# A change to a kernel

A Trainium2 kernel in raw Bass. Each change is traced through the code before it is run; then its result is given, and at the end why.

## The inputs

From the reference program:

~~~python
kernel_name = 'mk_vit_tower_d2_tok_img768_r4_24424e'
~~~

The reference program's inputs, by name, type and shape:

~~~text
x: float32 [64, 3, 64, 64]
L0_tok_ln_gamma: float32 [3840]
L0_tok_ln_beta: float32 [3840]
L0_tok_w: float32 [3840, 192]
L0_tok_b: float32 [192]
L0_attn_w_qkv: float32 [192, 576]
L0_attn_b_qkv: float32 [576]
L0_attn_scale: float32 [12]
L0_attn_w_proj: float32 [192, 192]
L0_attn_b_proj: float32 [192]
L0_ffn_gumbel_weights: float32 [3]
L0_ffn_n1l_g: float32 [192]
L0_ffn_n1l_b: float32 [192]
L0_ffn_n1s_g: float32 [192]
L0_ffn_n1s_b: float32 [192]
L0_ffn_w_qkv: float32 [192, 576]
L0_ffn_w_proj: float32 [192, 192]
L0_ffn_b_proj: float32 [192]
L0_ffn_n2l_g: float32 [192]
L0_ffn_n2l_b: float32 [192]
L0_ffn_n2s_g: float32 [192]
L0_ffn_n2s_b: float32 [192]
L0_ffn_w_fc1: float32 [192, 768]
L0_ffn_b_fc1: float32 [768]
L0_ffn_w_fc2: float32 [768, 192]
L0_ffn_b_fc2: float32 [192]
L1_attn_W_attn: float32 [576, 192]
L1_attn_W_out: float32 [192, 192]
L1_attn_lambda_q1: float32 [8]
L1_attn_lambda_k1: float32 [8]
L1_attn_lambda_q2: float32 [8]
L1_attn_lambda_k2: float32 [8]
L1_ffn_Wg: float32 [192, 4]
L1_ffn_bg: float32 [4]
L1_ffn_We: float32 [4, 192, 8]
L1_ffn_be: float32 [4, 8]
L1_ffn_W1: float32 [4, 8, 192, 768]
L1_ffn_b1: float32 [4, 8, 768]
L1_ffn_W2: float32 [4, 8, 768, 192]
L1_ffn_b2: float32 [4, 8, 192]
~~~

## The kernel

This version passes the check below. Parts that the changes do not touch are left out, as marked.

~~~python
from contextlib import ExitStack
import numpy as np
import concourse.bass as bass
from concourse import mybir
from concourse.alu_op_type import AluOpType as ALU
ACT = mybir.ActivationFunctionType
F32 = mybir.dt.float32
U32 = mybir.dt.uint32
I32 = mybir.dt.int32
F16 = mybir.dt.float16
AX_X = mybir.AxisListType.X
P = 128
# ... lines 13 to 18 left out
D = 192
# ... lines 20 to 26 left out
HID = 768
MC = HID // P
# ... lines 29 to 33 left out
BETAS, SQUARES, SQUARES_AT = 4, (5, 7), 256
NPATCH = PATCH * PATCH * NSH * NCH
KEEP = (D, D // 2, D // 3)
G, E, KG, KE = 4, 8, 2, 4
NE = G * E
EPS_LN, EPS_GATE = 1e-5, 1e-6
LAMBDA_INIT = 0.8 - 0.6 * float(np.exp(-0.3 * 12))
KSEL = KG * KE
# ... lines 42 to 47 stand in the diff
ROWN = D + NE
MAXT = KSEL * T + NE
GROUPS = ((0, 4), (4, 8))
WEIGH = 4
FIRST = 16
CELL = E * E + E
PACK, PACKED = 3, (NE + 1) // 3
NEG = -1.0e30
def tower_order():
    return [
        ("tok", "T", 0), ("pixels", "T", (0, 6)), ("ln", "A", 0), ("put", "A", 0), ("xT", "A", 0), ("pixels", "T", (6, 8)), ("qk", "A", (0, 0)),
# ... lines 59 to 85 left out
        ("cT", "R", 1), ("rows", "R", (4, 8)), ("begin", "R", 1), ("table", "R", 0),
    ]
def pixel_layout():
# ... lines 89 to 91 left out
    rows = np.full((NSH, FC * FP), -1, np.int64)
    for f, (c, i, j) in enumerate(order):
        for v, (di, dj) in enumerate(moves):
# ... lines 95 to 98 left out
def attended(n, s):
    return tuple(4 * n + s - d if 0 <= s - d < 4 else None for d in range(3))
# ... lines 101 to 107 left out
def vit_tower(nc, a, out):
    ctx = ExitStack()
    with ctx:
        def sb(name, shape, dtype=F32):
            return ctx.enter_context(nc.sbuf_tensor(name, shape, dtype))
        normed_rows = nc.dram_tensor("normed_rows", (TOK + P, ROWN), F32, kind="Internal").ap()
        sems = {}
        def sem(name):
            if name not in sems:
                sems[name] = ctx.enter_context(nc.semaphore(name))
            return sems[name]
        ident = sb("ident", [P, P])
# ... lines 120 to 135 left out
        b1_sb = sb("b1_sb", [P, MC])
# ... lines 137 to 142 left out
        weights["D"] = sb("wqkvD", [HC, 2, 3 * D])
        wout = {L: sb(f"wout{L}", [HC, 2, D]) for L in "ABS"}
        wout["D"] = sb("woutD", [P, 2, D])
# ... lines 146 to 194 left out
        at = [0]
        def view(parts, n):
            v = arena[0:parts, at[0]:at[0] + n]
            at[0] += n
            return v
# ... lines 200 to 209 left out
        at[0] = 0
# ... lines 211 to 216 left out
        behind_heads = at[0]
        qbd, prob, spread_v, qk = [], [], [], []
        for n in range(2):
            at[0] = n * behind_heads
# ... lines 221 to 224 left out
            if n == 0:
                hT_large = view(P, MC * HALF).rearrange("p (m t) -> p m t", m=MC)
                assert at[0] <= behind_heads
        ptbd = [view(P, H * P).rearrange("p (h b i) -> p h b i", h=H, b=TB) for _ in range(3)]
        behind_attention = at[0]
        at[0] = behind_heads
        hT = [view(P, MC * HALF).rearrange("p (m t) -> p m t", m=MC) for _ in range(3)] + [hT_large]
        at[0] = behind_heads
# ... lines 233 to 237 left out
        earlier = view(P, (T + 1) * NE).rearrange("p (t e) -> p t e", t=T + 1)
# ... lines 239 to 244 left out
        tilecmp = view(P, NE * (T - 1)).rearrange("p (e k) -> p e k", e=NE)
        cT = view(NE, T * P).rearrange("p (t x) -> p t x", t=T)
        y = view(P, T * D).rearrange("p (t d) -> p t d", t=T)
        xrow = view(P, T * ROWN).rearrange("p (t n) -> p t n", t=T)
        padrow = view(P, ROWN)
        assert max(at[0], behind_attention) <= 24320
        at[0] = 0
        mo_hT = view(P, MC * P).rearrange("p (m t) -> p m t", m=MC)
        mo_stage = view(P, STAGE * ROWN)
        mo_gates = view(P, 4 * NE)
        mo_x = view(P, 2 * P)
        mo_xT = view(P, 2 * P).rearrange("p (k t) -> p k t", k=2)
        mo_res = view(P, 2 * D)
        mo_new = view(P, 4 * D)
        mo_w1 = [w1_space[:, 0:W1N], wab[:, 0:W1N]] + [view(P, W1N) for _ in range(2)]
        mo_w2 = [w2_space[:], w2small[:, 0:W2N]] + [view(P, W2N) for _ in range(2)]
        assert at[0] <= behind_heads
        gparts = {}
        gat = 0
        for which, r_, n_ in (("G", 4, G), ("E", 4 * G, E)):
            for part, size in (("sel", r_ * n_), ("d", r_ * n_), ("mx", r_)):
                v = gwork[:, gat:gat + size]
                gparts[which, part] = v.rearrange("p (r e) -> p r e", e=n_) if part != "mx" else v
# ... lines 268 to 270 left out
        bank = [ctx.enter_context(nc.psum_tensor(f"bank{i}", [P, 512], F32)) for i in range(8)]
        full = [sem(f"bank{i}_full") for i in range(8)]
        free = [sem(f"bank{i}_free") for i in range(8)]
        uses, used = {}, [0] * 8
        turn, by_turn = {}, []
        def use(b, *key):
            uses[key] = (b, used[b])
            used[b] += 1
        def claim(*key):
            b, k = uses[key]
            if k:
                nc.tensor.wait_ge(free[b], k)
            return bank[b]
        def filled(eng, *key):
            b, k = uses[key]
            eng.wait_ge(full[b], k + 1)
            return bank[b]
        def was_read(eng, *key):
            b, k = uses[key]
            eng.wait_ge(free[b], k + 1)
        def full_of(*key):
            return full[uses[key][0]]
        def free_of(*key):
            return free[uses[key][0]]
        ORDER = tower_order()
        def plan(step, L, n):
            if step == "tok" and n == 0:
                for t in range(T):
                    use(t, "tok", t)
            elif step == "xT":
                for k in range(2):
                    use((k if n == 0 or L != "D" else 2 if n < 4 else 0), L, "xT", n, k)
            elif step == "qk":
                half, f = n
                for o in (f, 2 + f):
                    use(2 + o // 2, L, "qk", half, o)
            elif step == "V":
                for t in range(4 * n, 4 * n + 4):
                    use(t % 2, L, "V", t)
            elif step == "front":
                half, f = n
                use(2 + f, L, "score", half, f)
            elif step == "av":
                t, q, p = attended(*n)
                if t is not None:
                    turn[L, t] = len(by_turn)
                    by_turn.append((L, t))
                    use(4, L, "PT", t)
                if q is not None:
                    use(5 + turn[L, q] % 2, L, "oT", q)
                if p is not None:
                    use(7, L, "proj", p)
            elif step == "bias":
                use(7, "bias")
            elif step == "fc1":
                half, part, i = n
                for m in range(3 * part, 3 * part + 3):
                    use(m % 3, "fc1", i, m)
            elif step == "fc2":
                use(n % 3 if n < 4 else n % 2, "fc2", n)
            elif step == "heads_in":
                use(4 + n % 2, L, "qk", n)
                use(6, L, "V", n)
            elif step == "heads_out":
                use(7, L, "oT", n)
            elif step == "heads_proj":
                use(3, L, "proj", n)
            elif step == "norm":
                for q in range(*GROUPS[n]):
                    use(q % 2, "R", "xT", q)
                use(2, "logit", n)
            elif step == "places":
                use(4, "place", n)
            elif step == "counts":
# ... lines 345 to 351 stand in the diff
                for q in range(*GROUPS[n], 2):
                    use(1 + q // 2 % 2, "y0", q)
        for entry in ORDER:
            plan(*entry)
        use(3, "landed")
        moe_base = list(used)
        lots = {}
        def load(eng, lot, dst, src):
# ... lines 360 to 366 left out
        def load_expert(eng, u, e):
            one = bass.ds(e, 1)
            eng.dma_start(mo_w1[u], a["moe_w1"][one].rearrange("o p n -> p (o n)")).then_inc(sem(f"in_expert{u}"), 16)
            eng.dma_start(mo_w2[u], a["moe_w2"][one].rearrange("o p n -> p (o n)")).then_inc(sem(f"in_expert{u}"), 16)
        def expert_start(eng, e, least):
            return eng.value_load(starts[0:1, bass.ds(e, 1)], min_val=least, max_val=MAXT)
        block = ctx.enter_context(nc.Block())
        @block.sync
        def _(sp):
# ... lines 376 to 382 left out
            load(sp, "const", ident[:], a["ident"])
# ... lines 384 to 413 left out
            for g, (t0, t1) in enumerate(GROUPS):
# ... lines 415 to 423 left out
        def _(pool):
# ... lines 425 to 441 left out
            def gumbel():
# ... lines 443 to 456 left out
                for i in range(3):
                    nc.gpsimd.tensor_scalar(out=w2s[i][:], in0=w2[:, :, 0:KEEP[i]], scalar1=gum[:, i:i + 1], scalar2=None, op0=ALU.mult).then_inc(sem("small_weights"), 1)
# ... lines 459 to 469 left out
            def add_bias(L, n):
# ... lines 471 to 476 left out
                for t in range(4 * n, 4 * n + 4):
                    pool.wait_ge(sem(f"normed_{L}"), t + 1)
                    nc.gpsimd.tensor_tensor(out=res[:, t, :], in0=res[:, t, :], in1=by[:], op=ALU.add).then_inc(sem(f"biased_{L}"), 1)
            def weigh(t):
# ... lines 481 to 487 left out
                for b in range(0, H, H // WEIGH):
                    s = slice(b, b + H // WEIGH)
                    nc.gpsimd.tensor_tensor(out=o[:, s], in0=repeat(p[:, s], 3, HD), in1=repeat(v[:, s], 2, H), op=ALU.mult).then_inc(sem("D_weighed"), 1)
# ... lines 491 to 522 left out
            nc.gpsimd.tensor_tensor(out=packed[:, 1, :], in0=packed[:, 1, :], in1=packed[:, 0, :], op=ALU.add).then_inc(sem("starts_packed"), 1)
            pool.wait_ge(sem("padding_begun"), 16)
            for s in range(2):
                if s:
                    pool.wait_ge(sem("accumulated0"), 16)
                pool.indirect_dma_start(out=out, out_offset=bass.IndirectOffsetOnAxis(ap=number_u[:, 0:1], axis=0),
                                        in_=padrow[:, 0:D], in_offset=None, compute_op=ALU.add).then_inc(sem(f"accumulated{s}"), 16)
# ... lines 530 to 533 left out
            for n in range(4):
                if n:
                    pool.wait_ge(sem("rows_in"), 16 * n)
                if n >= STAGE:
                    pool.wait_ge(sem("rows_staged"), n - STAGE + 1)
                pool.indirect_dma_start(out=mo_stage[:, n % STAGE * ROWN:(n % STAGE + 1) * ROWN], out_offset=None, in_=normed_rows,
                                        in_offset=bass.IndirectOffsetOnAxis(ap=table_u[:, n:n + 1], axis=0)).then_inc(sem("rows_in"), 16)
            pool.wait_ge(sem("sums_begun"), 16 * T)
            pool.wait_ge(sem("landing_known"), 1)
            with pool.Fori(0, pairs) as pair:
                for s in range(2):
# ... lines 545 to 547 left out
                    added, result = pool.snap(pair * 16 + 16), pool.snap(i + 1)
                    pool.wait_ge(sem(f"accumulated{s}"), added)
# ... lines 550 to 554 left out
                    pool.indirect_dma_start(out=mo_stage[:, s * ROWN:(s + 1) * ROWN], out_offset=None, in_=normed_rows,
                                            in_offset=bass.IndirectOffsetOnAxis(ap=fetch_u[:, s:s + 1], axis=0)).then_inc(sem("rows_in"), 16)
# ... lines 557 to 560 left out
                    pool.indirect_dma_start(out=out, out_offset=bass.IndirectOffsetOnAxis(ap=number_u[:, s:s + 1], axis=0),
                                            in_=mo_res[:, s * D:(s + 1) * D], in_offset=None, compute_op=ALU.add).then_inc(sem(f"accumulated{s}"), 16)
            for s in range(2):
                pool.wait_ge(sem(f"accumulated{s}"), pool.snap(pairs * 16 + 16))
                pool.sem_inc(sem("adding"), 1)
            pool.wait_ge(sem("rows_in"), pool.snap(pairs * 32 + 64))
            pool.sem_inc(sem("fetching"), 1)
        @block.scalar
        def _(act):
# ... lines 570 to 573 left out
            def store_squares(n):
                act.wait_ge(sem("square_sums"), n + 1)
                nc.scalar.activation(square_rows[:, n * P:(n + 1) * P], bank[SQUARES[n]][:, SQUARES_AT:SQUARES_AT + P], ACT.Copy).then_inc(sem("square_rows"), 1)
# ... lines 577 to 581 left out
            nc.scalar.activation(beta_rows, bank[BETAS][:, 0:D], ACT.Copy, scale=1.0 / SQ).then_inc(sem("beta_rows"), 1)
# ... lines 583 to 705 left out
                    gate_exps(n)
                elif step_name == "rows":
                    number_rows(*n)
                elif step_name == "cT":
                    chosen_columns(*GROUPS[n])
                elif step_name == "begin":
                    sums_begin(*GROUPS[n])
# ... lines 713 to 725 stand in the diff
            first, end = expert_start(act, 0, 0), expert_start(act, 1, 1)
            for e in range(NE):
                after = expert_start(act, e + 2, 1) if e + 2 <= NE else None
                expert(e, first, end)
                first, end = end, after
        @block.vector
        def _(dve):
# ... lines 733 to 737 left out
            tt, ts, stt = nc.vector.tensor_tensor, nc.vector.tensor_scalar, nc.vector.scalar_tensor_tensor
            loaded(dve, "fold")
            nc.vector.tensor_copy(weff[:, :, D:D + 1], cnt.unsqueeze(2)).then_inc(sem("means_column"), 1)
            def beta_part(c):
                if c:
                    dve.wait_ge(sem("beta_step"), c)
                    ins = stt(out=betasum, in0=w5[:, c, ONPE, :], scalar=beta5[:, ONPE, c:c + 1], in1=betasum, op0=ALU.mult, op1=ALU.add)
                else:
                    ins = ts(out=betasum, in0=w5[:, c, ONPE, :], scalar1=beta5[:, ONPE, c:c + 1], scalar2=None, op0=ALU.mult)
                ins.then_inc(sem("beta_step"), 1)
            def fold_part(c):
                dve.wait_ge(sem("weff"), c + 1)
                if c:
                    dve.wait_ge(sem("fold_step"), c)
                    ins = tt(out=foldsum, in0=foldsum, in1=weff[:, c, 0:D], op=ALU.add)
# ... lines 753 to 755 left out
            for c in range(FC):
                dve.wait_ge(sem(f"in_filters{c}"), 16)
                ins = ts(out=weff[:, c, 0:D], in0=w5[:, c, 0, :], scalar1=gamma5[:, 0, c:c + 1], scalar2=None, op0=ALU.mult)
                for v in range(NSH):
                    if v:
                        ins = stt(out=weff[:, c, 0:D], in0=w5[:, c, v, :], scalar=gamma5[:, v, c:c + 1], in1=weff[:, c, 0:D], op0=ALU.mult, op1=ALU.add)
# ... lines 762 to 772 left out
            def tokenize(n):
                if n == 0:
                    filled(dve, "tok", 0)
                    filled(dve, "tok", 1)
                    nc.vector.tensor_copy(cbias[:], bank[0][:, 256:256 + D])
                    link(nc.vector.tensor_copy(colsum[:], bank[1][:, 256:256 + D]))
# ... lines 779 to 783 left out
                link(tt(out=tokst[:, s, 2:3], in0=tokst[:, s, 0:1], in1=tokst[:, s, 0:1], op=ALU.mult))
                link(tt(out=tokst[:, s, 2:3], in0=tokst[:, s, 1:2], in1=tokst[:, s, 2:3], op=ALU.subtract))
                ts(out=tokst[:, s, 2:3], in0=tokst[:, s, 2:3], scalar1=EPS_LN, scalar2=None, op0=ALU.add).then_inc(sem("tokvar"), 1)
                dve.wait_ge(sem("tokrstd"), n + 1)
                link(ts(out=tokst[:, s, 3:4], in0=tokst[:, s, 3:4], scalar1=-1.0, scalar2=None, op0=ALU.mult))
                for t in range(4 * n, 4 * n + 5):
                    if t < 4 * n + 4:
                        ps = bank[uses["tok", t][0]]
                        stt(out=tmpt[:, t % 2, :], in0=colsum[:], scalar=tokst[:, t, 0:1], in1=ps[:, 0:D], op0=ALU.mult, op1=ALU.subtract).then_inc(free_of("tok", t), 1)
                    if t > 4 * n:
                        q = t - 1
                        was_read(dve, "tok", q)
                        link(stt(out=h[:, q, :], in0=tmpt[:, q % 2, :], scalar=tokst[:, q, 3:4], in1=cbias[:], op0=ALU.mult, op1=ALU.add))
# ... lines 797 to 817 left out
            def layernorm(L, n):
                src, dst = STREAMS[L]
                dve.wait_ge(sem("ln_rstd"), ln[L, n])
                for t in range(*group(L, n)):
                    ts(out=dst[:, t, :], in0=src[:, t, :], scalar1=mv[:, t, 0:1], scalar2=rstd[:, t:t + 1],
                       op0=ALU.subtract, op1=ALU.mult).then_inc(sem(f"normed_{L}"), 1)
# ... lines 824 to 829 left out
            def softmax_front(L, n, f):
# ... lines 831 to 833 left out
                if L == "A":
                    stt(out=p, in0=sc, scalar=cols_sb[:, COL["scaleA"] + f:COL["scaleA"] + f + 1], in1=repeat(selfmask[:], 1, IB), op0=ALU.mult, op1=ALU.add).then_inc(free_of(L, "score", n, f), 1)
# ... lines 836 to 839 left out
            def softmax_back(L, n, f):
# ... lines 841 to 844 left out
                tt(out=p, in0=p, in1=repeat(srec[:, f, :], 2, NTOK), op=ALU.mult).then_inc(sem(f"{L}_probs"), 1)
            def attend(L, n, s):
                res = {"A": h, "B": z}[L]
                t, _, p = attended(n, s)
                if t is not None:
# ... lines 850 to 854 left out
                    tt(out=ptbd[k % 3], in0=repeat(src, 2, TB),
                       in1=repeat(repeat(blockmask[:], 1, H), 3, NTOK), op=ALU.mult).then_inc(free_of(L, "PT", t), 1)
                if p is not None:
                    dve.wait_ge(sem(f"biased_{L}"), p + 1)
                    ps = filled(dve, L, "proj", p)
                    tt(out=res[:, p, :], in0=ps[:, 0:D], in1=res[:, p, :], op=ALU.add).then_inc(free_of(L, "proj", p), 1)
            def add_ffn(t):
                dve.wait_ge(sem("biased_M"), t + 1)
                ps = filled(dve, "fc2", t)
                tt(out=z[:, t, :], in0=ps[:, 0:D], in1=z[:, t, :], op=ALU.add).then_inc(free_of("fc2", t), 1)
# ... lines 865 to 881 left out
            def choose_top(which, lg, R, n, k):
# ... lines 883 to 885 left out
                if which == "E":
                    cells = cmpa[:, 0:R * CELL]
                    flat = lg.rearrange("p r e -> p (r e)")
                    for w in (n // 2, n // 4, n // 8):
                        pairs = flat.rearrange("p (q s w) -> p q s w", s=2, w=w)
                        low, high = pairs[:, :, 0, :], pairs[:, :, 1, :]
# ... lines 892 to 914 left out
            def normalize_rows(n):
                dve.wait_ge(sem("ln_rstd"), ln["R", n])
                for t in range(*GROUPS[n]):
                    ts(out=xrow[:, t, 0:D], in0=h[:, t, :], scalar1=mv[:, t, 0:1], scalar2=rstd[:, t:t + 1],
                       op0=ALU.subtract, op1=ALU.mult).then_inc(sem("normed_R"), 1)
            def gates(g, t0, t1):
# ... lines 921 to 928 left out
                tt(out=lgE.rearrange("p (r g) e -> p r (g e)", r=R), in0=lg[:, :, G:G + NE], in1=repeat(route[:, G:G + NE], 1, R), op=ALU.add).then_inc(free_of("logit", g), 1)
# ... lines 930 to 943 left out
            def slots(g, t0, t1):
# ... lines 945 to 948 left out
                tt(out=mine, in0=place, in1=repeat(slot1[:], 1, R), op=ALU.add).then_inc(free_of("place", g), 1)
# ... lines 950 to 985 left out
            def number_tokens(part, c0, c1):
                ps = filled(dve, "table", part)
                link(ts(out=padding[:, c0:c1], in0=ps[:, 0:c1 - c0], scalar1=0.0, scalar2=numbers[:, 0:1], op0=ALU.is_equal, op1=ALU.mult))
                stt(out=table_u[:, c0:c1], in0=ps[:, 0:c1 - c0], scalar=float(TOK), in1=padding[:, c0:c1], op0=ALU.add, op1=ALU.add).then_inc(free_of("table", part), 1)
                was_read(dve, "table", part)
            def count_tiles():
# ... lines 992 to 997 left out
                link(nc.vector.tensor_tensor_scan(out=tiles_f[:, 2, :], data0=ones[:, 0:NE], data1=tiles_f[:, 1, :], initial=0.0, op0=ALU.mult, op1=ALU.add))
                link(nc.vector.tensor_copy(starts[:, 1:NE + 1], tiles_f[:, 2, :]))
                link(ts(out=odd, in0=starts[:, NE:NE + 1], scalar1=1, scalar2=None, op0=ALU.bitwise_and))
                link(stt(out=first_f[:, 0:NE], in0=tiles_f[:, 2, :], scalar=numbers[:, 0:1], in1=tiles_f[:, 1, :], op0=ALU.is_le, op1=ALU.mult))
                nc.vector.reduce_sum(first_f[:, NE:NE + 1], first_f[:, 0:NE], AX_X).then_inc(sem("first_tiles"), 1)
                link(tt(out=starts[:, NE:NE + 1], in0=starts[:, NE:NE + 1], in1=odd, op=ALU.add))
                link(ts(out=starts[:, NE + 1:NE + 2], in0=starts[:, NE:NE + 1], scalar1=1, scalar2=None, op0=ALU.logical_shift_right))
                nc.vector.memset(starts[:, 0:1], 0).then_inc(sem("table_ready"), 1)
            def head_scores(t):
# ... lines 1007 to 1011 left out
                tt(out=pr, in0=repeat(k, 1, H), in1=repeat(q, 2, H), op=ALU.mult).then_inc(free_of("D", "qk", t), 1)
# ... lines 1013 to 1018 left out
            def head_probs(q):
# ... lines 1020 to 1024 left out
                link(tt(out=mx, in0=mx, in1=headfac[:].rearrange("p s h -> p (s h)"), op=ALU.mult))
                link(tt(out=sc3, in0=sc3, in1=repeat(mx, 2, H), op=ALU.mult))
                if q >= 2:
                    dve.wait_ge(sem("D_weighed"), WEIGH * (q - 1))
                tt(out=peff[q % 2], in0=sc[:, 0:H * H], in1=sc[:, H * H:2 * H * H], op=ALU.add).then_inc(sem("D_probs"), 1)
            def add_heads(q):
                ps = filled(dve, "D", "proj", q)
                tt(out=h[:, q, :], in0=ps[:, 0:D], in1=h[:, q, :], op=ALU.add).then_inc(free_of("D", "proj", q), 1)
            for step_name, L, n in ORDER:
# ... lines 1034 to 1042 left out
                elif step_name == "bias":
                    loaded(dve, "small")
                    ps = filled(dve, "bias")
                    tt(out=bias["A"][:], in0=ps[:, 0:D], in1=bias["A"][:], op=ALU.add).then_inc(free_of("bias"), 1)
# ... lines 1047 to 1074 left out
                elif step_name == "table":
                    build_table()
            ps = filled(dve, "landed")
            nc.vector.tensor_copy(landed[:], ps[0:1, 0:P]).then_inc(free_of("landed"), 1)
            was_read(dve, "landed")
            link(nc.vector.tensor_copy(parity[:], iota[0:1, :]))
            link(ts(out=parity[:], in0=parity[:], scalar1=1, scalar2=None, op0=ALU.bitwise_and))
            link(tt(out=landed[:], in0=landed[:], in1=parity[:], op=ALU.add))
            link(ts(out=landed[:], in0=landed[:], scalar1=1, scalar2=None, op0=ALU.logical_shift_right))
            link(ts(out=landed[:], in0=landed[:], scalar1=16, scalar2=16, op0=ALU.mult, op1=ALU.add))
# ... lines 1085 to 1097 stand in the diff
            take_columns(0)
            stage_rows(1)
            with dve.Fori(0, NE) as e:
                first = dve.value_load(starts[0:1, bass.ds(e, 1)], min_val=0, max_val=MAXT - 1)
                end = dve.value_load(starts[0:1, bass.ds(e + 1, 1)], min_val=1, max_val=MAXT)
                with dve.Fori(first, end) as i:
                    take_columns(i + 1)
# ... lines 1105 to 1120 stand in the diff
            mm = nc.tensor.matmul
            pe.wait_ge(sem("ones_set"), 2)
            def tokens(n, c):
                pe.wait_ge(sem("weff"), c + 1)
                pe.wait_ge(sem(f"in_later{c}" if n else f"in_pixels{c}"), 16)
                for t in range(*GROUPS[n]):
                    ps = claim("tok", t) if c == 0 else bank[t]
                    at = (t - 4 * n) * P
                    mm(ps[:, 0:D + 1], xf[n][:, c, at:at + P], weff[:, c, :], start=(c == 0), stop=(c == FC - 1))
            def squares(n, c):
                pe.wait_ge(sem("squares"), squared[n, c])
                for q in range(4):
                    ins = mm(bank[SQUARES[n]][q * SQ:(q + 1) * SQ, SQUARES_AT:SQUARES_AT + P], cnt_wide[:, c, :], xsq[n][:, c, q * P:(q + 1) * P],
# ... lines 1134 to 1137 left out
            def betas(c):
                pe.wait_ge(sem(f"in_filters{c}"), 16)
                for v in range(ONPE):
                    ins = mm(bank[BETAS][v * SQ:(v + 1) * SQ, 0:D], beta_wide[:, v, c, :], w5[:, c, v, :], start=(c == 0), stop=(c == FC - 1), skip_group_check=True)
                if c == FC - 1:
                    ins.then_inc(sem("beta_sums"), 1)
            def square_columns(n):
                pe.wait_ge(sem("square_rows"), n + 1)
                for t in range(*GROUPS[n]):
                    q = (t - 4 * n) * SQ
                    mm(bank[t][:, D + 1:D + 2], square_rows[q:q + 1, n * P:(n + 1) * P], ones[q:q + 1, 0:1], start=False, stop=True, skip_group_check=True).then_inc(full_of("tok", t), 1)
            def tokenize():
# ... lines 1150 to 1157 left out
                mm(bank[0][:, 256:256 + D], ones[0:1, :], tokb[:], start=False, stop=False, skip_group_check=True)
                pe.wait_ge(sem("beta_step"), FC)
                mm(bank[0][:, 256:256 + D], ones[0:FP, :], betasum, start=False, stop=False, skip_group_check=True)
                pe.wait_ge(sem("fold_step"), FC)
                mm(bank[1][:, 256:256 + D], ones[0:FP, :], foldsum, start=False, stop=True, skip_group_check=True)
                pe.wait_ge(sem("beta_rows"), 1)
                mm(bank[0][:, 256:256 + D], ones[:], beta_rows, start=False, stop=True, skip_group_check=True)
# ... lines 1165 to 1171 left out
            def transposes(L, n):
                t0, t1 = group(L, n)
                for k in range(2):
                    ps = bank[uses[L, "xT", n, k][0]] if k and t1 - t0 == 1 else claim(L, "xT", n, k)
                    for t in range(t0, t1):
# ... lines 1177 to 1179 left out
                        ins = nc.tensor.transpose(ps[0:HC, j * P:(j + 1) * P], xn[:, t, k * HC:(k + 1) * HC], ident[:])
                    ins.then_inc(full_of(L, "xT", n, k), 1)
            def queries_keys(L, n, f):
# ... lines 1183 to 1186 left out
                for o in (f, 2 + f):
                    ps = claim(L, "qk", n, o)
                    for k in range(2):
                        ins = mm(ps[0:HC, :], W[:, k, o * HC:(o + 1) * HC], xT[:, k, n * HALF:(n + 1) * HALF], start=(k == 0), stop=(k == 1))
                    ins.then_inc(full_of(L, "qk", n, o), 1)
            def values(L, n):
# ... lines 1193 to 1196 left out
                for t in range(4 * n, 4 * n + 4):
                    ps = claim(L, "V", t)
                    for k in range(2):
                        ins = mm(ps[:, 0:D], xT[:, k, t * P:(t + 1) * P], W[:, k, 2 * D:3 * D], start=(k == 0), stop=(k == 1))
# ... lines 1201 to 1294 left out
            def logits(g, t0, t1):
                logit = claim("logit", g)
                for t in range(t0, t1 + 1):
                    if t < t1:
                        pe.wait_ge(sem("normed_R"), t + 1)
                        ps = claim("R", "xT", t)
                        for k in range(2):
                            ins = nc.tensor.transpose(ps[0:HC, k * P:(k + 1) * P], xrow[:, t, k * HC:(k + 1) * HC], ident[:])
                        ins.then_inc(full_of("R", "xT", t), 1)
                    if t > t0:
                        q = t - 1
                        was_read(pe, "R", "xT", q)
                        for k in range(2):
                            ins = mm(logit[:, (q - t0) * (G + NE):(q - t0 + 1) * (G + NE)], xT[:, k, q * P:(q + 1) * P], wr[:, k, :], start=(k == 0), stop=(k == 1))
                ins.then_inc(full_of("logit", g), 1)
            def places(g, t0, t1):
# ... lines 1311 to 1314 left out
                mm(ps[:, 0:(t1 - t0) * NE], ones[:], earlier[:, t0:t1, :], start=True, stop=False)
                mm(ps[:, 0:(t1 - t0) * NE], prefix[:], sel[:, t0:t1, :], start=False, stop=True).then_inc(full_of("place", g), 1)
            def chosen_columns(t0, t1):
                pe.wait_ge(sem("chosen"), GROUPS.index((t0, t1)) + 1)
                ps = claim("cT", t0)
                for t in range(t0, t1):
                    ins = nc.tensor.transpose(ps[0:NE, (t - t0) * P:(t - t0 + 1) * P], xrow[:, t, D:ROWN], ident[:])
                ins.then_inc(full_of("cT", t0), 1)
            def sums_begin(t0, t1):
                was_read(pe, "cT", t0)
                for t in range(t0, t1, 2):
# ... lines 1326 to 1328 left out
                    mm(ps[:, 0:2 * D], ident[:], h[:, t:t + 2, :].rearrange("p t d -> p (t d)"), start=True, stop=False)
                    for q in range(2):
                        ins = mm(ps[:, q * D:(q + 1) * D], cT[:, t + q, :], b2all[:], start=False, stop=(q == 1))
# ... lines 1332 to 1334 left out
            for step_name, L, n in ORDER:
# ... lines 1336 to 1367 left out
                elif step_name == "counts":
                    mm(claim("counts")[:, 0:NE], ones[:], earlier[:, T, :], start=True, stop=True).then_inc(full_of("counts"), 1)
                elif step_name == "table":
                    pe.wait_ge(sem("starts_packed"), 1)
                    held = [three_starts(j) for j in range(8)]
                    ps = claim("table", 0)
                    pe.wait_ge(sem("row_numbers"), T)
                    pe.wait_ge(sem("tile_hot"), 1)
                    for q in range(T * KSEL):
                        ins = mm(ps[:, 0:FIRST], row_hot[:, q // KSEL, :, q % KSEL], tile_hot[:, q, 0:FIRST], start=(q == 0), stop=(q == T * KSEL - 1))
                    ins.then_inc(full_of("table", 0), 1)
                    ps = claim("table", 1)
                    for c in range(4):
                        pe.wait_ge(sem("tile_hot"), c + 2)
                        for q in range(c * 2 * KSEL, (c + 1) * 2 * KSEL):
                            ins = mm(ps[:, 0:MAXT - FIRST], row_hot[:, q // KSEL, :, q % KSEL], tile_hot[:, q, FIRST:MAXT], start=(q == 0), stop=(q == T * KSEL - 1))
                    ins.then_inc(full_of("table", 1), 1)
                elif step_name == "cT":
                    chosen_columns(*GROUPS[n])
                elif step_name == "begin":
                    sums_begin(*GROUPS[n])
# ... lines 1389 to 1423 stand in the diff
            for e in range(NE):
                end = tile_start(e + 1)
                expert(e, first, end)
                first = end
        for k, v in lots.items():
            assert v == LOT[k], (k, v)
def kernel(**inputs):
    import concourse.bacc as bacc
    from concourse.bass_utils import run_bass_kernel_spmd
    f32 = np.float32
    i = {k: np.asarray(v) for k, v in inputs.items()}
    order, rows = pixel_layout()
    padded = np.pad(i["x"], ((0, 0), (0, 0), (1, 1), (1, 1)))
    xf = np.zeros((FC * FP, B, SIDE, SIDE), f32)
    for f, (c, r, w) in enumerate(order):
        xf[f] = padded[:, c, r + 1:r + 1 + IMG:PATCH, w + 1:w + 1 + IMG:PATCH][:, :SIDE, :SIDE]
    xf = xf.reshape(FC, FP, TOK)
    def by_shift(a):
        a = np.concatenate([a, np.zeros((1,) + a.shape[1:], a.dtype)])
        return a[rows]
    w5 = by_shift(i["L0_tok_w"]).reshape(NSH, FC, FP, D).transpose(1, 2, 0, 3)
    arr = {
        "xf": xf, "w5": w5,
        "fold": np.concatenate([by_shift(i["L0_tok_ln_gamma"]), by_shift(i["L0_tok_ln_beta"]), ((rows >= 0).sum(0) / NPATCH).astype(f32)[None]]
                               ).reshape(2 * NSH + 1, FC, FP).transpose(2, 0, 1).reshape(FP, 2 * NSH * FC + FC),
        "ident": np.eye(P, dtype=f32),
        "blockmask": (np.arange(P)[:, None] // NTOK == np.arange(TB)[None, :]).astype(f32),
        "wqkvA": i["L0_attn_w_qkv"], "woutA": i["L0_attn_w_proj"],
        "wqkvB": i["L0_ffn_w_qkv"], "woutB": i["L0_ffn_w_proj"],
        "wqkvD": i["L1_attn_W_attn"].T,
        "woutD": np.stack([i["L1_attn_W_out"].T[:P], np.tile(i["L1_attn_W_out"].T[P:], (2, 1))], 1),
        "gum": i["L0_ffn_gumbel_weights"].reshape(1, 3),
        "lamv": np.stack([i["L1_attn_lambda_q1"], i["L1_attn_lambda_k1"], i["L1_attn_lambda_q2"], i["L1_attn_lambda_k2"]])[None],
        "b1": i["L0_ffn_b_fc1"].reshape(MC, P).T, "w1": i["L0_ffn_w_fc1"], "w2": i["L0_ffn_w_fc2"],
        "wr": np.concatenate([i["L1_ffn_Wg"], i["L1_ffn_We"].transpose(1, 0, 2).reshape(D, NE)], 1),
        "moe_w1": np.concatenate([i["L1_ffn_W1"].reshape(NE, D, HID)[:, :P],
                                  i["L1_ffn_W1"].reshape(NE, D, HID)[:, P:].reshape(NE, REST, MC // 2, 2, P).transpose(0, 3, 1, 2, 4).reshape(NE, P, MC // 2 * P)], 2),
        "moe_w2": np.concatenate([i["L1_ffn_W2"].reshape(NE, MC, P, D).transpose(0, 2, 1, 3).reshape(NE, P, MC * D),
                                  i["L1_ffn_b1"].reshape(NE, MC, P).transpose(0, 2, 1)], 2),
        "moe_b2": i["L1_ffn_b2"].reshape(NE, D),
    }
    c = np.arange(HC)
    arr["headmask"] = (c[:, None] // HD % QH == np.arange(QH)[None, :]).astype(f32)
    j = np.arange(NTOK)
    arr["selfmask"] = np.where((c % NTOK)[:, None] == j[None, :], np.where(j > 0, NEG, 0.0)[None, :], 0.0).astype(f32)
    arr["numbers"] = (np.arange(T + 1)[None, :] * P + np.arange(P)[:, None]).astype(f32)
    arr["iota"] = np.tile(np.arange(P, dtype=f32)[None], (P, 1))
    arr["slot1"] = np.tile((np.arange(NE) * SLOTS + 1.0).astype(f32)[None], (P, 1))
    arr["prefix"] = (np.arange(P)[:, None] < np.arange(P)[None, :]).astype(f32)
    arr["steps"] = np.tile((np.arange(1, T) * P).astype(f32)[None], (P, 1))
    arr["tri"] = np.tile(np.where(np.arange(E)[None, :] < np.arange(E)[:, None], 0.0, np.finfo(f32).tiny).astype(f32).reshape(1, E * E), (P, 1))
# ... lines 1475 to 1477 left out
    arr["route"] = np.concatenate([i["L1_ffn_bg"], i["L1_ffn_be"].reshape(NE)])[None]
    colv = np.zeros((HC, 26), f32)
    colv[:, 0:4] = i["L0_attn_b_qkv"][:4 * HC].reshape(4, HC).T
    for at, name in ((4, "n1l"), (8, "n1s"), (12, "n2l"), (16, "n2s")):
        colv[:, at:at + 2] = i[f"L0_ffn_{name}_g"].reshape(2, HC).T
        colv[:, at + 2:at + 4] = i[f"L0_ffn_{name}_b"].reshape(2, HC).T
    colv[:, 20:22] = np.repeat(i["L0_attn_scale"], NTOK).reshape(2, HC).T
    colv[:, 22:24] = i["L0_attn_b_qkv"][4 * HC:].reshape(2, HC).T
    arr["cols"] = colv
    nc = bacc.Bacc("TRN2", target_bir_lowering=False, num_devices=1)
    arrays = {f"in_{k}_dram": np.ascontiguousarray(v) for k, v in arr.items()}
# ... lines 1489 to 1492 left out
    return r.results[0]["out_0_dram"][:TOK].reshape(B, NTOK, D)
~~~

## The check

Each version is built for the chip and then run in the instruction-level simulator with its race detector on. The run must end, and the outputs must be finite and agree with the reference within bounds. A version can fail by a data race, a semaphore race, a deadlock, NaN or inf, wrong values, a read of memory that it has not written, or a refusal by the build. The simulator fills memory that was never written with NaN and refuses most reads of bytes that still belong to an earlier tile.

## Change 1, to the kernel above

~~~diff
--- before.py
+++ after.py
@@ -42,6 +42,10 @@
 SLOTS = TOK
 W2N = MC * D + MC
 AHEAD = 4
+LOW_HIDDEN = ((0, 0), (1, 0), (2, 0), (3, 0), (0, 2), (4, 0), (5, 0), (2, 2), (4, 2))
+HIGH_HIDDEN = ((3, 1), (4, 1), (0, 1), (5, 1), (2, 1), (3, 2), (1, 1), (1, 2), (5, 2))
+HIDDEN_DONE = (0, 3, 2, 1, 4, 5)
+COLUMNS_AT, COLUMN_BANKS = P, (2, 5)
 STAGE = 2
 REST = D - P
 W1N = HID + MC // 2 * P
@@ -345,7 +349,7 @@
                 use(4, "counts")
             elif step == "table":
                 use(0, "table", 0)
-                use(5, "table", 1)
+                use(7, "table", 1)
             elif step == "cT":
                 use(0, "cT", GROUPS[n][0])
             elif step == "begin":
@@ -713,13 +717,13 @@
             def expert(e, first, end):
                 u = e % AHEAD
                 if e and e + AHEAD - 1 < NE:
-                    act.wait_ge(full[0], first + moe_base[0])
+                    act.wait_ge(full[1], first + moe_base[1])
                     load_expert(act, (u + AHEAD - 1) % AHEAD, e + AHEAD - 1)
                 b1 = mo_w2[u][:, MC * D:W2N]
                 act.wait_ge(sem(f"in_expert{u}"), 32 * (e // AHEAD + 1))
                 with act.Fori(first, end) as i:
-                    act.wait_ge(full[0], i + moe_base[0])
-                    for m in range(MC):
+                    act.wait_ge(full[1], i + moe_base[1])
+                    for m in HIDDEN_DONE:
                         act.wait_ge(full[2 + m], i + (moe_base[2 + m] + 1))
                         nc.scalar.activation(mo_hT[:, m, :], bank[2 + m][:, 0:P], ACT.Gelu, bias=b1[:, m:m + 1]).then_inc(free[2 + m], 1)
             act.wait_ge(sem("table_ready"), 1)
@@ -1085,13 +1089,15 @@
             dve.sem_inc(sem("landing_known"), 1)
             def stage_rows(i):
                 dve.wait_ge(sem("rows_in"), i * 16 + 16)
-                dve.wait_ge(full[1], i + moe_base[1])
+                dve.wait_ge(sem("columns_full"), i)
                 nc.vector.tensor_copy(mo_gates[:, bass.ds(i % 4 * NE, NE)], mo_stage[:, bass.ds(i % STAGE * ROWN + D, NE)])
                 nc.vector.tensor_copy(mo_x[:, D:2 * P], mo_stage[:, bass.ds(i % STAGE * ROWN + P, REST)])
                 nc.vector.tensor_copy(mo_x[:, 0:D], mo_stage[:, bass.ds(i % STAGE * ROWN, D)]).then_inc(sem("rows_staged"), 1)
             def take_columns(i):
-                dve.wait_ge(full[1], i + (moe_base[1] + 1))
-                nc.vector.tensor_copy(mo_xT.rearrange("p k t -> p (k t)"), bank[1][:, 0:2 * P]).then_inc(free[1], 1)
+                dve.wait_ge(sem("columns_full"), i + 1)
+                for r, b in enumerate(COLUMN_BANKS):
+                    ins = nc.vector.tensor_copy(mo_xT[:, :, r * REST:(r + 1) * REST], bank[b][:, COLUMNS_AT:COLUMNS_AT + P].rearrange("p (k t) -> p k t", k=2))
+                ins.then_inc(sem("columns_taken"), 1)
             dve.wait_ge(sem("table_ready"), 1)
             stage_rows(0)
             number_tokens(1, FIRST, MAXT)
@@ -1105,16 +1111,19 @@
                     stage_rows(i + 2)
                     gate, to = dve.snap(i % 4 * NE + e), dve.snap(i % 2 * D)
                     new = dve.snap(i % 4 * D)
-                    added, summing = dve.snap(i + 1), dve.snap(i + (moe_base[0] + 1))
+                    added, low, high = dve.snap(i + 1), dve.snap(i + (moe_base[0] + 1)), dve.snap(i + (moe_base[1] + 1))
                     half, tile, ahead = dve.snap(i % 2), dve.snap(i + 0), dve.snap(i + 4)
                     nc.vector.tensor_copy(fetch_u[:, bass.ds(half, 1)], table_u[:, bass.ds(ahead, 1)]).then_inc(sem("fetch_set"), 1)
-                    dve.wait_ge(full[0], summing)
+                    dve.wait_ge(full[0], low)
                     ts(out=mo_new[:, bass.ds(new, D)], in0=bank[0][:, 0:D], scalar1=mo_gates[:, bass.ds(gate, 1)], scalar2=None, op0=ALU.mult).then_inc(free[0], 1)
+                    dve.wait_ge(full[1], high)
+                    dve.wait_ge(free[0], low)
+                    stt(out=mo_new[:, bass.ds(new, D)], in0=bank[1][:, 0:D], scalar=mo_gates[:, bass.ds(gate, 1)], in1=mo_new[:, bass.ds(new, D)], op0=ALU.mult, op1=ALU.add).then_inc(free[1], 1)
                     dve.sem_inc(sem("scaling"), 1)
                     dve.wait_ge(sem("result_free"), added)
                     dve.sem_inc(sem("scaling"), 1)
                     nc.vector.tensor_copy(number_u[:, bass.ds(half, 1)], table_u[:, bass.ds(tile, 1)])
-                    dve.wait_ge(free[0], summing)
+                    dve.wait_ge(free[1], high)
                     nc.vector.tensor_copy(mo_res[:, bass.ds(to, D)], mo_new[:, bass.ds(new, D)]).then_inc(sem("result_ready"), 1)
         @block.tensor
         def _(pe):
@@ -1389,35 +1398,49 @@
             ps = claim("landed")
             pe.wait_ge(sem("first_tiles"), 1)
             mm(ps[0:1, 0:P], first_f[:, NE:NE + 1], ident[:], start=True, stop=True).then_inc(full_of("landed"), 1)
-            def transpose_rows(i):
-                pe.wait_ge(sem("rows_staged"), i + 1)
+            def transpose_rows():
                 for k in range(2):
-                    ins = nc.tensor.transpose(bank[1][:, k * P:(k + 1) * P], mo_x[:, k * P:(k + 1) * P], ident[:])
-                ins.then_inc(full[1], 1)
+                    at = COLUMNS_AT + k * REST
+                    for r, b in zip((0, REST), COLUMN_BANKS):
+                        ins = nc.tensor.transpose(bank[b][:, at:at + REST], mo_x[r:r + REST, k * P:(k + 1) * P], ident[r:r + REST, r:r + REST])
+                ins.then_inc(sem("columns_full"), 1)
             held += [three_starts(j) for j in range(8, PACKED)]
             def tile_start(e):
                 v = held[e // PACK]
                 return pe.snap(v % P if e % PACK == 0 else v // P % P if e % PACK == 1 else v // (P * P))
-            pe.wait_ge(free[1], moe_base[1])
-            transpose_rows(0)
+            for b in COLUMN_BANKS:
+                pe.wait_ge(free[b], moe_base[b])
+            pe.wait_ge(sem("rows_staged"), 1)
+            transpose_rows()
+            def first_product(w1e, r, m, chunk, count):
+                c = HID + m // 2 * P if chunk == 2 else m * P
+                count[m] += 1
+                ins = mm(bank[2 + m][:, 0:P], w1e[r:r + REST, c:c + P], mo_xT[r:r + REST, chunk // 2, :], start=(count[m] == 1), stop=(count[m] == 3))
+                if count[m] == 3:
+                    ins.then_inc(full[2 + m], 1)
             def expert(e, first, end):
                 u = e % AHEAD
                 w1e = mo_w1[u]
                 w2e = mo_w2[u][:, 0:MC * D].rearrange("p (m d) -> p m d", m=MC)
                 pe.wait_ge(sem(f"in_expert{u}"), 32 * (e // AHEAD + 1))
                 with pe.Fori(first, end) as i:
-                    pe.wait_ge(free[1], i + (moe_base[1] + 1))
-                    for m in range(MC):
-                        mm(bank[2 + m][:, 0:P], w1e[:, m * P:(m + 1) * P], mo_xT[:, 0, :], start=True, stop=False)
-                    for m in range(MC):
-                        r, c = m % 2 * REST, HID + m // 2 * P
-                        mm(bank[2 + m][:, 0:P], w1e[r:r + REST, c:c + P], mo_xT[r:r + REST, 1, :], start=False, stop=True).then_inc(full[2 + m], 1)
-                    transpose_rows(i + 1)
+                    pe.wait_ge(sem("columns_taken"), i + 1)
+                    count = [0] * MC
+                    for (m, chunk), (m_high, chunk_high) in zip(LOW_HIDDEN, HIGH_HIDDEN):
+                        first_product(w1e, 0, m, chunk, count)
+                        first_product(w1e, REST, m_high, chunk_high, count)
                     pe.wait_ge(free[0], i + moe_base[0])
-                    for m in range(MC):
+                    pe.wait_ge(free[1], i + moe_base[1])
+                    for n, m in enumerate(HIDDEN_DONE):
+                        if n == 2:
+                            transpose_rows()
+                        if n == 1:
+                            pe.wait_ge(sem("rows_staged"), i + 2)
                         pe.wait_ge(free[2 + m], i + (moe_base[2 + m] + 1))
-                        ins = mm(bank[0][:, 0:D], mo_hT[:, m, :], w2e[:, m, :], start=(m == 0), stop=(m == MC - 1))
-                    ins.then_inc(full[0], 1)
+                        for r, b in ((0, 0), (REST, 1)):
+                            ins = mm(bank[b][:, 0:D], mo_hT[r:r + REST, m, :], w2e[r:r + REST, m, :], start=(n == 0), stop=(n == MC - 1))
+                            if n == MC - 1:
+                                ins.then_inc(full[b], 1)
             for m in range(MC):
                 pe.wait_ge(free[2 + m], moe_base[2 + m])
             first = tile_start(0)
~~~

### Trace

Step 1. The diff, hunk by hunk.
- Constants: `LOW_HIDDEN`, `HIGH_HIDDEN`, `HIDDEN_DONE`, `COLUMNS_AT = 128`, `COLUMN_BANKS = (2, 5)`.
- Plan: `use(7, "table", 1)` instead of bank 5; `moe_base[5]` falls by one and `moe_base[7]` rises by one.
- ACT: waits move from `full[0]` to `full[1]`; Gelu runs in `HIDDEN_DONE` order.
- DVE helpers: `columns_full` and `columns_taken` replace `full[1]`/`free[1]`; columns are read from banks 2 and 5, columns 128:256.
- DVE tile: a second PSUM sum in bank 1, added by `stt` into `mo_new`.
- PE: 64-row transposes, 18 first products of 64 rows, and a second product split over banks 0 and 1.

Step 2. Table on bank 7. `claim("table", 1)` waits for all earlier uses of bank 7 to be freed. The table is the last entry of ORDER, so its use index is the last. Can an earlier use lack its free? The old program waited `pe.wait_ge(free[2 + m], moe_base[2 + m])` with m = 5, so the full count was reachable. `number_tokens` finds the bank through `uses`, and PE waits for free[7] again before the experts. Columns needed are MAXT-16 = 80 with T = 8, within a bank.

Step 3. Coverage of the first product. Low list: chunk 0 for m = 0,1,2,3,4,5 and chunk 2 for 0,2,4. High list: chunk 1 for 3,4,0,5,2,1 and chunk 2 for 3,1,5. Each m therefore gets three terms. Chunk 2 uses `c = HID + m // 2 * P` with r = 0 for even m and 64 for odd, which is the packing `(0, 3, 1, 2, 4)` of moe_w1. `mo_xT[:, 1, :]` holds the rest columns on both halves, because `mo_x[:, D:2 * P]` repeats columns 128:192. The values agree.

Step 4. Start, stop and order. Issue order by m: 0L 3H 1L 4H 2L 0H 3L 5H 0L 2H 4L 3H 5L 1H 2L 1H 4L 5H. Third terms fall at positions 8 (m0), 11 (m3), 14 (m2), 15 (m1), 16 (m4), 17 (m5). That is `HIDDEN_DONE` = 0,3,2,1,4,5, so ACT and PE wait in finishing order. `count` is remade in each traced body, so start sits on the first term of each bank.

Step 5. Do two row tiles write one bank together? The Trainium skill's PSUM page says different row tiles may not access one bank at the same time. Nearest cross-tile pair: bank 2 (m = 0), 0H at position 5 and 0L at 8. Between them 3L at position 6 occupies the low tile. Matmuls start and end in program order, so 0H ends no later than 3L, and 0L follows 3L on the same rows. Other cross-tile pairs are at least 5 apart: 3H/3L 1 and 6, then 11; 2L/2H 4, 9, 14; 5H/5L 7, 12, 17; 4H/4L 3, 10; 1L/1H 2, 13. The second product keeps low in bank 0 and high in bank 1. Transposes keep low in bank 2 and high in bank 5, and the next tile opens those with 0L and 3H, the same halves.

Step 6. Transposes. Input `mo_x[r:r+64, k*128:...]` is [64,128], identity `ident[r:r+64, r:r+64]` is a true identity on the same partitions, output [128,64] at 128 + 64k. `take_columns` reads 128:256 as (k, t) and stores tokens r*64 on. Shapes and token order hold. A start clears bits of the whole bank, not data; at n == 2 all hidden groups have been closed, so no open group loses its bits. Later, the hidden start in banks 2 and 5 comes after `columns_taken`.

Step 7. Does a transpose meet ACT in banks 2 or 5? At n = 0 PE waits for free[2] (m = 0), at n = 1 for free[5] (m = 3), both at i + base + 1, and the transposes come at the head of n = 2. The two Gelu reads are done. ACT then reads banks 4, 3, 6, 7 while DVE reads 2 and 5. ACT reads 2 again only after the next hidden fill, itself behind `columns_taken`. The old data there (y0 in bank 2) is covered by the loop over `COLUMN_BANKS`.

Step 8. Counts. Before the loop columns_full = 1; tile i makes it i+2. `take_columns(0)` needs 1, `stage_rows(1)` needs 1. Tile 0: PE needs columns_taken 1, rows_staged 2 (`stage_rows(1)`), then makes columns_full 2; DVE needs 2 for `take_columns(1)` and `stage_rows(2)`. Tile 5: PE needs taken 6, staged 7 (`stage_rows(6)`, from DVE tile 4), makes 7; DVE needs 7. Last tile N-1: PE needs staged N+1, from DVE tile N-2. No cycle appears. `stage_rows(0)` lost a real bank wait, yet DVE earlier ran `filled(dve, "landed")`, and that matmul is issued after every ORDER step on PE.

Step 9. Is one increment on the last of several instructions enough? columns_full sits on the last transpose, and matmuls complete in program order by the TensorE page. columns_taken sits on the second copy; VectorE is a strict FIFO, so the bank 2 copy is complete. The overwrite of mo_xT by `take_columns(i + 1)` follows columns_full i+2, behind all first products of tile i.

Step 10. Second product and its consumers. PE waits free[0] and free[1] at i + base; DVE frees each once per tile. DVE: `ts` writes mo_new and increments free[0] to base0+i+1; `dve.wait_ge(free[0], low)` orders the read-back, and `stt` has one PSUM input, one SBUF tensor and a pointer scalar, all at partition 0. `dve.wait_ge(free[1], high)` precedes the copy to mo_res. Both halves carry the same gate, so the sum is the full product scaled.

Step 11. mo_hT and expert buffers. ACT waits full[1] ≥ i + base, that is tile i-1's last bank 1 matmul, issued after the last bank 0 one. So both halves of mo_hT have been read. `load_expert` waits full[1] at `first`, covering every tile of expert e-1.

Step 12. Left out: the Pool loop's waits, the total of semaphores (two more here), and the allocation of registers (one more DVE snap). The printed lines show no use of full[1] or free[1] by name outside those altered.

Step 13. No fault was found. The riskiest new access is the transposes into banks 2 and 5, which ACT also reads; it is closed by the `free[2 + m]` waits of n = 0 and n = 1 before `if n == 2`. The interleaved row tiles are next, closed by the spacing in step 5. A remaining doubt is a stricter view of row tiles in the simulator. The forecast is a pass.

Verdict before the run: it passes the check (chance of passing: 82 in 100).

### Result

The version failed with a data race.

~~~text
PsumBankConflict: PSUM bank conflict (core 0): PE WRITE(bank2) and the earlier PE WRITE(bank2) both use PSUM bank 2, partitions 0-31, and nothing orders them: the earlier instruction is PE instruction #1883 and engine PE is only synchronized with PE instructions through #1882. PSUM collision: two Tensor Engine matmuls from different row tiles (stationary operands at SBUF partitions 0 and 64, tiling mode 64x128) write the same PSUM bank quadrant (partitions 0-127 and 0-127) without ordering. The PE array runs different row tiles of one tiling mode concurrently; on trn2 this is NRT error 1004 (PSUM_COLLISION) at 4 or more fp32 columns per matmul and silently wrong sums at 1-2 columns.
Prior Instruction I-6275 :  PE Matmult wait:S[columns_taken]>=R[PE_tmp_6272] out=[dt.float32@bank2_set:[[512, 128], [1, 128]]] in=[dt.float32@arena_set+1600:[[24320, 64], [1, 128]], dt.float32@w1_space_set:[[1536, 64], [1, 128]]] start_tensor_calc=True stop_tensor_calc=False tile_size=(64, 128) tile_position=(0, 0) 
Current Instruction I-6280 :  PE Matmult out=[dt.float32@bank2_set:[[512, 128], [1, 128]]] in=[dt.float32@arena_set+1558080:[[24320, 64], [1, 128]], dt.float32@w1_space_set+98304:[[1536, 64], [1, 128]]] start_tensor_calc=False stop_tensor_calc=False tile_size=(64, 128) tile_position=(64, 0) 
~~~

## Trying a fix

The prior write is the start term of m = 0, rows 0-63, bank 2; the current one, at SBUF partition 64, is chunk 1 of m = 0, from the fourth entry of `HIGH_HIDDEN`. PE is synchronized only through #1882, and the prior write is #1883. No semaphore wait lies between them. Step 5 took spacing and completion order for ordering, but different row tiles run concurrently. All six hidden banks change row tile this way. A repair must put a PE wait on a completed matmul at each change. Grouping the low terms of even m with the high terms of odd m, then swapping banks, needs one wait per tile instead of one per change. Transposes and second products already keep to one row tile or follow `free` waits.

~~~diff
--- before.py
+++ after.py
@@ -43,6 +43,6 @@
 W2N = MC * D + MC
 AHEAD = 4
-LOW_HIDDEN = ((0, 0), (1, 0), (2, 0), (3, 0), (0, 2), (4, 0), (5, 0), (2, 2), (4, 2))
-HIGH_HIDDEN = ((3, 1), (4, 1), (0, 1), (5, 1), (2, 1), (3, 2), (1, 1), (1, 2), (5, 2))
+LOW_HIDDEN = ((0, 0), (0, 2), (2, 0), (2, 2), (4, 0), (4, 2), (3, 0), (1, 0), (5, 0))
+HIGH_HIDDEN = ((3, 1), (3, 2), (1, 1), (1, 2), (5, 1), (5, 2), (0, 1), (2, 1), (4, 1))
 HIDDEN_DONE = (0, 3, 2, 1, 4, 5)
 COLUMNS_AT, COLUMN_BANKS = P, (2, 5)
@@ -1419,4 +1419,5 @@
                 if count[m] == 3:
                     ins.then_inc(full[2 + m], 1)
+                return ins
             def expert(e, first, end):
                 u = e % AHEAD
@@ -1427,7 +1428,10 @@
                     pe.wait_ge(sem("columns_taken"), i + 1)
                     count = [0] * MC
-                    for (m, chunk), (m_high, chunk_high) in zip(LOW_HIDDEN, HIGH_HIDDEN):
+                    for q, ((m, chunk), (m_high, chunk_high)) in enumerate(zip(LOW_HIDDEN, HIGH_HIDDEN)):
                         first_product(w1e, 0, m, chunk, count)
-                        first_product(w1e, REST, m_high, chunk_high, count)
+                        ins = first_product(w1e, REST, m_high, chunk_high, count)
+                        if q == MC - 1:
+                            ins.then_inc(sem("hidden_halves"), 1)
+                            pe.wait_ge(sem("hidden_halves"), i + 1)
                     pe.wait_ge(free[0], i + moe_base[0])
                     pe.wait_ge(free[1], i + moe_base[1])
~~~

The first six pairs write banks 2, 4, 6 from low rows and 3, 5, 7 from high rows. Their last matmul carries the increment, and the wait precedes all three swapped pairs. Each m keeps three terms, with start and stop from `count`. Banks 2 and 5 still finish first, and the transposes stay guarded by the `free[2 + m]` waits of n = 0 and n = 1. Risks are one more semaphore, a checker that wants both row tiles to signal, and a later fault that the first one hid. Chance of passing: 83 in 100.

The patched version passed the check.

The run confirms that one PE wait on `hidden_halves`, between the sixth and seventh pairs, clears the conflict in all six hidden banks; the patched version was not run on a chip. It cures the fault, and gives up overlap between the first six pairs and the swapped three. `HIDDEN_DONE` no longer matches finishing order, now 3, 0, 1, 2, 5, 4. The cause says "fourth entry of `HIGH_HIDDEN`"; (0, 1) is the third. It also says that a repair must put a wait at each change of row tile; giving each bank to one row half alone would keep the rule as well.

## Why change 1 failed

The Trainium skill's PSUM page states the rule: different row tiles may not access the same PSUM bank at the same time, and ensuring it is up to software.

The PSUM page and the message give error 1004 for 4 or more columns, and here there are 128. Whether writes five issues apart really overlap on a chip is not run.

The earlier kernel sent each hidden bank one 128-row product and one 64-row half, never two row tiles of the 64-row mode.

The trace in hindsight. Step 5 was wrong. It quoted the rule that different row tiles may not access one bank together, then closed it with "Matmuls start and end in program order, so 0H ends no later than 3L". That made issue distance stand in for synchronization. The TensorE page has row tiles running concurrently and one matmul's drain overlapping the next one's fill, so a later start on the same rows does not show that an earlier write has landed.

Its nearest pair, 5 and 8, is counted correctly, but its list of the others left out the pair 0 and 5 in bank 2, which the checker met first. Step 13 kept "a stricter view of row tiles in the simulator" as a doubt but still forecast a pass at 82. Its statement that the interleaved row tiles are "closed by the spacing in step 5" is false with step 5.

Steps 3 and 4, the coverage and finishing order, hold for the failing version. The patched version keeps the coverage of step 3, and adds the wait that step 5 did without.

To carry over. When a change splits one PSUM accumulation into matmuls on different row tiles, list which row halves write each bank and require one half per bank, or between the two halves an explicit PE drain or a semaphore wait that only the completion of the earlier half's writes can satisfy; distance in the PE queue is not that ordering.
